# A change to a kernel

A Trainium2 kernel in raw Bass. Each change is traced through the code before it is run; then its result is given, and at the end why.

## The inputs

The reference program's inputs, by name, type and shape:

~~~text
x: float32 [128, 128, 256]
adj: float32 [128, 128, 128]
L0_gnn_W_t: float32 [256, 256]
L0_gnn_b_t: float32 [256]
L0_gnn_W_h: float32 [256, 256]
L0_gnn_theta: float32 [256, 256]
L1_gnn_w_se: float32 [3, 256]
L1_gnn_b_se: float32 [3]
L1_gnn_conv1_w: float32 [256, 256, 1]
L1_gnn_bn1_g: float32 [256]
L1_gnn_bn1_b: float32 [256]
L1_gnn_bn1_m: float32 [256]
L1_gnn_bn1_v: float32 [256]
L1_gnn_conv2_w: float32 [256, 256, 17]
L1_gnn_bn2_g: float32 [256]
L1_gnn_bn2_b: float32 [256]
L1_gnn_bn2_m: float32 [256]
L1_gnn_bn2_v: float32 [256]
L1_gnn_w_msg: float32 [256, 256]
L1_gnn_b_msg: float32 [256]
L1_gnn_w_ih: float32 [768, 512]
L1_gnn_b_ih: float32 [768]
L1_gnn_w_hh: float32 [768, 256]
L1_gnn_b_hh: float32 [768]
~~~

## The kernel

This version passes the check below. Parts that the changes do not touch are left out, as marked.

~~~python
from contextlib import ExitStack
import numpy as np
import concourse.bass as bass
from concourse import mybir
F32 = mybir.dt.float32
F32R = mybir.dt.float32r
ALU = mybir.AluOpType
ACT = mybir.ActivationFunctionType
P = 128
D = 256
KD = D // P
EPS = 1e-5
TAPS = 17
L = P + TAPS // 2
SLOTS = L // 2
REST = (L - P) // 2
CW = 64
CHUNKS = D // CW
def reached(eng, sem, count):
    if isinstance(count, int) and count <= 0:
        return
    eng.wait_ge(sem, count)
def pipeline(eng, units, stages, step, peeled=0, unroll=2):
    first = max(stages, peeled)
# ... lines 25 to 43 left out
def phase_a(nc, G, x_n, x_t, adj_t, w0, b_t, masks, x1_t, taps, taps_s, dft_w, w_spec, w_c1, bn1, dft_f, keep, s_spec):
# ... lines 45 to 47 left out
    RING = 4
# ... lines 49 to 53 left out
    with ExitStack() as ctx:
        def sb(name, shape, dt=F32):
            return ctx.enter_context(nc.sbuf_tensor("a_" + name, shape, dt))
        def sem(name):
            return ctx.enter_context(nc.semaphore("a_" + name))
# ... lines 59 to 70 left out
        mk = sb("mk", [P, 5])
        c_raw = sb("c_raw", [P, KD, D])
        c_scaled = sb("c_scaled", [P, KD, D])
        bn = sb("bn", [P, 4, KD])
# ... lines 75 to 86 left out
        at = sb("at", [P, RING, 2, P])
# ... lines 88 to 125 left out
        s_wh = sem("weights_high")
        s_wl = sem("weights_low")
# ... lines 128 to 235 left out
        def _(act):
# ... lines 237 to 242 left out
            def step(i, n, k, live):
# ... lines 244 to 254 left out
                def spectra_out(q, c):
                    at_step = q % 16
                    half, first = at_step // 8, at_step % 8 * 8 + 2 * c
# ... lines 258 to 260 left out
                    nc.scalar.activation(spec[:, half, :, first:first + 2], ps_w[:, 0:GW].rearrange("p (d j) -> p d j", j=2),
                                         ACT.Copy).then_inc(s_gw, 1)
                if i == pairs - 2:
                    act.wait_ge(s_cw, 48)
                    nc.scalar.activation(f[:, 0], f_raw[:, :], ACT.Copy).then_inc(s_ch, 1)
                    nc.scalar.activation(ones_kept, ones0[:, :], ACT.Copy)
                if i == pairs + 4:
                    act.wait_ge(s_bc, 1)
                    nc.scalar.activation(shift_h[:, :], ps_shift, ACT.Copy).then_inc(s_ch, 1)
                if i == pairs + 5:
                    act.wait_ge(s_cn, 9)
                    nc.scalar.activation(c_h, c_scaled[:, :, :], ACT.Copy).then_inc(s_ch, 1)
# ... lines 273 to 280 left out
                if live(1):
# ... lines 282 to 285 left out
                    nc.scalar.activation(xh[:, v], xt[:, r], ACT.Copy).then_inc(s_xh, 1)
                if ahead(7):
                    spectra_out(t - 7, 3)
                if live(1):
# ... lines 290 to 292 left out
                    nc.scalar.activation(ah[:, v], at[:, r], ACT.Copy).then_inc(s_ah, 1)
# ... lines 294 to 297 left out
                if ahead(1) and tn % TB == 1:
# ... lines 299 to 301 left out
                    nc.scalar.activation(th[:, :], tr[:, :], ACT.Copy).then_inc(s_th, 1)
                if live(2):
                    f_high(1)
                    reached(act, s_mix, p2 - 1)
                    nc.scalar.activation(het[:, u], ps_hh[:, 2 * u:2 * u + 2, D:2 * D], ACT.Copy).then_inc(s_het, 1)
                if ahead(6):
                    spectra_out(t - 6, 1)
                if live(7):
# ... lines 310 to 312 left out
                    nc.scalar.activation(x1t[:, v], ps_t[:, :, :], ACT.Copy).then_inc(s_x1t, 1)
# ... lines 314 to 320 left out
        def _(pool):
# ... lines 322 to 328 left out
            def step(i, n, k, live):
# ... lines 330 to 344 left out
                if live(1):
# ... lines 346 to 348 left out
                    nc.gpsimd.tensor_tensor(xl[:, v], xt[:, (n - 1) % RING], xh[:, v].bitcast(F32), ALU.subtract).then_inc(s_xl, 1)
# ... lines 350 to 355 left out
                if live(1):
# ... lines 357 to 359 left out
                    nc.gpsimd.tensor_tensor(al[:, v], at[:, (n - 1) % RING], ah[:, v].bitcast(F32), ALU.subtract).then_inc(s_al, 1)
            written_out(pairs, STAGES, step, UNROLL, LEAD)
        @block.vector
        def _(dve):
            dve.wait_ge(s_k, 4)
            dve.wait_ge(s_wh, 3)
            nc.vector.tensor_tensor(w_lo[:, :, :], w_raw[:, :, :], w_hi[:, :, :].bitcast(F32), ALU.subtract).then_inc(s_wl, 1)
            nc.vector.scalar_tensor_tensor(dw[:, :], dw_hi[:, :].bitcast(F32), mk[0:ROWS, 3:4], dw_raw[:, :],
                                           ALU.mult, ALU.add).then_inc(s_wl, 1)
            nc.vector.tensor_tensor(bt_l[:, :], bt_raw[:, :], bt_hr[:, :].bitcast(F32), ALU.subtract).then_inc(s_wl, 1)
            nc.vector.tensor_scalar(bt_h[:, :], bt_hr[:, :].bitcast(F32), mk[:, 0:1], None, ALU.mult).then_inc(s_wl, 1)
            dve.wait_ge(s_wl, 4)
            for b in range(2):
                nc.vector.scalar_tensor_tensor(bt_rows[:, b], bt_l[:, :], mk[:, 1:2], bt_h[:, :], ALU.mult, ALU.add).then_inc(s_wl, 1)
            def step(i, n, k, live):
# ... lines 375 to 379 left out
                if i == pairs - 3:
                    dve.wait_ge(s_cw, 48)
                    nc.vector.tensor_scalar(ve[:, :], bn[:, 3], EPS, None, ALU.add).then_inc(s_cn, 1)
                if i == pairs:
                    dve.wait_ge(s_rs, 1)
                    nc.vector.tensor_tensor(scale[:, :], bn[:, 0], rs[:, :], ALU.mult).then_inc(s_cn, 1)
                    dve.wait_ge(s_cn, 2)
                    nc.vector.tensor_tensor(mscale[:, :], bn[:, 2], scale[:, :], ALU.mult).then_inc(s_cn, 1)
# ... lines 388 to 390 left out
                    nc.vector.tensor_tensor(shift[:, :], bn[:, 1], mscale[:, :], ALU.subtract).then_inc(s_cn, 1)
# ... lines 392 to 396 left out
                    nc.vector.tensor_tensor(f[:, 1], f_raw[:, :], f[:, 0].bitcast(F32), ALU.subtract).then_inc(s_cl, 1)
                if i == pairs + 4:
                    dve.wait_ge(s_ch, 2)
                    nc.vector.tensor_tensor(shift_l[:, :], ps_shift, shift_h[:, :].bitcast(F32), ALU.subtract).then_inc(s_cn, 1)
# ... lines 401 to 403 left out
                    nc.vector.tensor_scalar(shift_m[:, :], shift_h[:, :].bitcast(F32), mk[:, 0:1], None, ALU.mult).then_inc(s_cn, 1)
                if i == pairs + 5:
                    dve.wait_ge(s_cn, 10)
                    for b in range(2):
                        nc.vector.scalar_tensor_tensor(shift_rows[:, b], shift_l[:, :], mk[:, 1:2], shift_m[:, :], ALU.mult, ALU.add).then_inc(s_cl, 1)
                    dve.wait_ge(s_ch, 3)
                    nc.vector.tensor_tensor(c_l, c_scaled[:, :, :], c_h.bitcast(F32), ALU.subtract).then_inc(s_cl, 1)
# ... lines 411 to 414 left out
                if live(5):
# ... lines 416 to 423 left out
                    dve.wait_ge(s_wh, 3)
# ... lines 425 to 463 left out
                if ahead(1) and tn % TB == 1:
# ... lines 465 to 467 left out
                    nc.vector.tensor_tensor(tl[:, :], tr[:, :], th[:, :].bitcast(F32), ALU.subtract).then_inc(s_tl, 1)
            written_out(pairs, STAGES, step, UNROLL, LEAD)
        @block.tensor
        def _(pe):
            pe.wait_ge(s_wl, 6)
            pe.wait_ge(s_wh, 4)
# ... lines 474 to 550 left out
def phase_spectrum(nc, G, x1_t, keep, x_spec, s_spec, w, w_spec, s_w):
    B = 2
    T = B * P
    units = G // B
    RING = 4
    stored = 4 * KD * CHUNKS // 2
    with ExitStack() as ctx:
        def sb(name, shape, dt=F32):
            return ctx.enter_context(nc.sbuf_tensor("s_" + name, shape, dt))
        def sem(name):
            return ctx.enter_context(nc.semaphore("s_" + name))
# ... lines 562 to 567 left out
        rest = sb("rest", [P, B, KD, L])
# ... lines 569 to 578 left out
        s_xs = sem("spectrum_summed")
        block = ctx.enter_context(nc.Block())
        @block.sync
        def _(sp):
            def step(i, u, k, live):
                if live(0):
                    reached(sp, s_xl, i - RING + 1)
                    sp.dma_start(x[:, u], x1_t[:, :, bass.ts(i, T)]).then_inc(s_x[u], 16)
# ... lines 587 to 592 left out
        def _(pool):
            def step(i, u, k, live):
                if live(1):
# ... lines 596 to 598 left out
                    nc.gpsimd.tensor_tensor(xl[:, (u - 1) % 2], x[:, r], xh[:, (u - 1) % 2].bitcast(F32), ALU.subtract).then_inc(s_xl, 1)
            pipeline(pool, units, 5, step, unroll=RING)
        @block.scalar
        def _(act):
            def step(i, u, k, live):
                if live(4):
                    p = i - 4
                    for b in range(B):
                        reached(act, s_f, B * p + b + 1)
                        reached(act, s_xs, B * (p - 1) + b + 1)
                        nc.scalar.activation(rest[:, b], ps_f[:, b, :, L:2 * L], ACT.Copy).then_inc(s_fr, 1)
                if live(1):
# ... lines 611 to 614 left out
                    nc.scalar.activation(xh[:, (u - 1) % 2], x[:, r], ACT.Copy).then_inc(s_xh, 1)
# ... lines 616 to 622 left out
        def _(dve):
            def step(i, u, k, live):
                if live(4):
# ... lines 626 to 629 left out
                    for b in range(B):
                        reached(dve, s_fr, B * p + b + 1)
                        nc.vector.tensor_tensor(x_spec.rearrange("p c s r g -> p g c (s r)")[:, bass.ds(B * p + b, 1)].rearrange("p o c d -> p (o c) d"),
                                                ps_f[:, b, :, 0:L], rest[:, b], ALU.add).then_inc(s_xs, 1)
                if live(2):
# ... lines 635 to 637 left out
                    nc.vector.scalar_tensor_tensor(hl[:, u % 2], ps_c[:, r], 0.0, hh[:, u % 2].bitcast(F32), ALU.max, ALU.subtract).then_inc(s_hl, 1)
# ... lines 639 to 665 left out
def phase_product(nc, G, x_spec, w, w_spec, y_spec, y_rest, keep, s_w):
    BUFS = 4
    SPLIT = 3
    with ExitStack() as ctx:
        def sb(name, shape, dt=F32):
            return ctx.enter_context(nc.sbuf_tensor("m_" + name, shape, dt))
        def sem(name):
            return ctx.enter_context(nc.semaphore("m_" + name))
# ... lines 674 to 677 left out
        yh, yl = (keep[:, n * 4 * D:(n + 1) * 4 * D].rearrange("p (b r d) -> p b r d", b=2, r=2).bitcast(F32R) for n in range(2))
        ps = ctx.enter_context(nc.psum_tensor("m_ps", [P, BUFS, 2, 2, D], F32))
        s_hi = sem("x_then_filters_high")
        s_wl = sem("filters_low")
# ... lines 682 to 684 left out
        s_yh = sem("rest_high")
        s_yl = sem("rest_low")
# ... lines 687 to 697 left out
        def _(sp):
            def step(i, u, k, live):
# ... lines 700 to 702 left out
                if live(7):
                    s = i - 7
                    if is_rest(s):
                        reached(sp, s_yl, s + 1)
                        for part, rows in enumerate((yh, yl)):
                            sp.dma_start(y_rest[part, :, 2 * s:2 * s + 2], rows[:, s % 2].bitcast(F32)).then_inc(s_rest[s % 2], 16)
                    else:
                        reached(sp, s_ys, s)
                        sp.dma_start(y_spec[bass.ds(2 * s - 2 * REST, 2)].rearrange("d g c -> g d c"), place(s)).then_inc(s_out, 16)
# ... lines 712 to 716 left out
        def _(act):
            def step(i, u, k, live):
                if live(1):
# ... lines 720 to 723 left out
                    nc.scalar.activation(xh[:, v], x_spec[:, :, bass.ds(s, 1)].rearrange("p c o r g -> p c (o r) g"), ACT.Copy).then_inc(s_hi, 1)
                    reached(act, s_w[b], (at_block * (UNROLL // (2 * PAIRS)) + n // (2 * PAIRS) + 1) * 16)
                    nc.scalar.activation(wh[:, v], w[:, b, :, :, n % 2], ACT.Copy).then_inc(s_hi, 1)
                if live(3):
                    s, b = i - 3, (u - 3) % BUFS
                    if not is_rest(s):
                        act.wait_ge(s_yl, REST - 1)
                    reached(act, s_m, s + 1)
                    nc.scalar.activation(place(s), ps[:, b, 0], ACT.Copy).then_inc(s_yc, 1)
                if live(3) and is_rest(i - 3):
# ... lines 734 to 737 left out
                    nc.scalar.activation(yh[:, s % 2], place(s), ACT.Copy).then_inc(s_yh, 1)
            pipeline(act, SLOTS, STAGES, step, unroll=UNROLL)
        @block.vector
        def _(dve):
            def step(i, u, k, live):
                if live(1):
# ... lines 744 to 749 left out
                    nc.vector.tensor_tensor(wl[:, v], w[:, n // 2 % PAIRS, :, :, n % 2], wh[:, v].bitcast(F32), ALU.subtract).then_inc(s_wl, 1)
                if live(3):
                    s, b = i - 3, (u - 3) % BUFS
                    if not (isinstance(s, int) and s == 0):
                        reached(dve, s_yc, s + 1)
                        nc.vector.tensor_tensor(place(s)[:, 0], place(s)[:, 0], ps[:, b, 1, 0], ALU.subtract).then_inc(s_ys, 1)
                if live(3) and is_rest(i - 3):
                    s = i - 3
                    reached(dve, s_yh, s + 1)
                    nc.vector.tensor_tensor(yl[:, s % 2], place(s), yh[:, s % 2].bitcast(F32), ALU.subtract).then_inc(s_yl, 1)
            pipeline(dve, SLOTS, STAGES, step, unroll=UNROLL)
        @block.tensor
        def _(pe):
            def three_passes(out, part, v, filters, start, stop):
                for c in range(KD):
                    for t, (xx, ww) in enumerate(((xl, wh), (xh, wl), (xh, wh))):
                        last = nc.tensor.matmul(out.rearrange("p r (q c) -> p r q c", q=CHUNKS), xx[:, v, c, part],
# ... lines 767 to 769 left out
            def step(i, u, k, live):
                if live(2):
                    s, b, v = i - 2, (u - 2) % BUFS, (u - 2) % SPLIT
                    reached(pe, s_wl, s + 1)
                    if isinstance(s, int) and s == BUFS:
                        pe.wait_ge(s_yc, 1)
                    reached(pe, s_ys, s - BUFS)
                    re, im, both = slice(0, 1), slice(1, 2), slice(0, 2)
                    if isinstance(s, int) and s == 0:
# ... lines 779 to 785 left out
def phase_c(nc, G, x1_t, y_spec, y_rest, dft_i, dft_r, bn2, masks, adj_t, w_ih, w_hh, w_ms, b_ih, b_hh, b_msg, b_se, form, y_n):
    B = 4
    T = B * P
    groups = G // B
    MW = w_ms.shape[-1]
    NS = 3
    NR = B * 3 * 3 * NS
    with ExitStack() as ctx:
        def sb(name, shape, dt=F32):
            return ctx.enter_context(nc.sbuf_tensor("c_" + name, shape, dt))
        def sem(name):
            return ctx.enter_context(nc.semaphore("c_" + name))
        wi_h = sb("wi_h", [P, 2 * KD, 3 * D], F32R)
        wi_l = sb("wi_l", [P, 2 * KD, 3 * D], F32R)
        wh_h = sb("wh_h", [P, KD, 3 * D], F32R)
        wh_l = sb("wh_l", [P, KD, 3 * D], F32R)
        wm_h = sb("wm_h", [P, KD, MW], F32R)
        wm_l = sb("wm_l", [P, KD, MW], F32R)
        work = sb("work", [P, 9, T])
        wi_raw = work[:, 0:6].rearrange("p a t -> p (a t)").rearrange("p (c o) -> p c o", c=2 * KD)
        wh_raw = work[:, 6:9].rearrange("p a t -> p (a t)").rearrange("p (c o) -> p c o", c=KD)
        wm_raw = sb("wm_raw", [P, KD, MW])
        bi = sb("bi", [P, 3, KD])
        bh = sb("bh", [P, 3, KD])
        brz = sb("brz", [P, 2, KD])
        bsum = sb("bsum", [P, 2, KD])
        bm_row = sb("bm_row", [P, 2, D])
        bs_row = sb("bs_row", [P, 2, NS])
        fm = sb("fm", [NR, B])
        ident = sb("ident", [P, P])
        neg_half = sb("neg_half", [P, B])
        x1 = sb("x1", [P, 2, KD, T])
        xg = sb("xg", [P, 2, KD, T])
        di_raw = sb("di_raw", [P, P])
        di = sb("di", [P, 2, P], F32R)
        RR = 3 * B * 2 * REST
        dr = sb("dr", [RR, T], F32R)
        bn = sb("bn", [P, 4, KD])
# ... lines 824 to 827 left out
        shift2 = sb("shift2", [P, KD])
        mk = sb("mk", [P, 5])
        yf = sb("yf", [P, 2, B, D])
        yr = sb("yr", [RR, 2, D], F32R)
        yh = sb("yh", [P, B, D], F32R)
        yl = sb("yl", [P, B, D], F32R)
        xs = sb("xs", [P, KD, T])
        t2 = sb("t2", [P, KD, T])
        at = sb("at", [P, 2, B, P])
        xh = sb("xh", [P, 2, KD, T], F32R)
        xl = sb("xl", [P, 2, KD, T], F32R)
        ch = sb("ch", [P, 2, KD, T], F32R)
        cl = sb("cl", [P, 2, KD, T], F32R)
# ... lines 841 to 852 left out
        nh = sb("nh", [P, 2, KD, T], F32R)
        nl = sb("nl", [P, 2, KD, T], F32R)
        tr, rr, hn, npre, nn, tz, xa, nb = (work[:, n] for n in range(8))
        yt = sb("yt", [P, KD, T])
# ... lines 857 to 863 left out
        dr_raw = yo[0:RR, 0:2].rearrange("p b d -> p (b d)")
        dr_h = yo[0:RR, 2:4].rearrange("p b d -> p (b d)").bitcast(F32R)
        ps_g = ctx.enter_context(nc.psum_tensor("c_ps_g", [P, 3, T], F32))
        ps_s = ctx.enter_context(nc.psum_tensor("c_ps_s", [P, T], F32))
        ps_m = ctx.enter_context(nc.psum_tensor("c_ps_m", [P, 2, T], F32))
        ps_y = ctx.enter_context(nc.psum_tensor("c_ps_y", [P, B, D], F32))
        s_w = sem("message_weights_loaded")
        s_wg = [sem("w_hh_loaded"), sem("w_ih_loaded")]
        s_b = sem("biases_loaded")
        s_wh = sem("weights_high")
        s_wl = sem("weights_low")
        s_c = sem("constants")
        s_c1 = sem("constants_first_step")
        s_k = sem("constants_set")
        s_x = [sem("x1_loaded0"), sem("x1_loaded1")]
        s_at = [sem("adj_loaded0"), sem("adj_loaded1")]
        s_xg = [sem("x1_again_loaded0"), sem("x1_again_loaded1")]
        s_yf = [sem("y_spectrum_loaded0"), sem("y_spectrum_loaded1")]
        s_yr = [sem("y_rest_loaded0"), sem("y_rest_loaded1")]
        s_k2 = sem("conv2_constants_loaded")
        s_dh = sem("inverse_transform_high")
        s_dl = sem("inverse_transform_low")
        s_n2c = sem("conv2_normalisation")
        s_rs2 = sem("conv2_rsqrt")
        s_yh = sem("y_high")
        s_yl = sem("y_low")
        s_inv = sem("inverse_transformed")
        s_t2 = sem("conv2_residual_added")
        s_xs = sem("x1_shifted")
# ... lines 893 to 939 left out
        def loaded(eng, sems, per_group, g, u):
            reached(eng, sems[u], (g + (2 - u)) * (8 * per_group))
# ... lines 942 to 976 stand in the diff
                    sp.dma_start(y_n[:, bass.ts(g, B * D)].rearrange("p (b d) -> p b d", b=B), yo[:, :, :]).then_inc(s_out, 16)
            pipeline(sp, groups, 5, step)
# ... lines 979 to 981 left out
        def _(act):
            act.wait_ge(s_w, 16)
            nc.scalar.activation(wm_h[:, :, :], wm_raw[:, :, :], ACT.Copy).then_inc(s_wh, 1)
            def r_tanh(g, j):
                reached(act, s_gr, 2 * g + j + 1)
                reached(act, s_rr, 2 * g + j)
                nc.scalar.activation(tr[:, :], ps_g[:, R_BANK[j], :], ACT.Tanh, bias=brz[:, 0, j:j + 1], scale=0.5).then_inc(s_tr, 1)
# ... lines 989 to 992 left out
            def z_tanh(g, j):
                reached(act, s_gz, 2 * g + j + 1)
                reached(act, s_nb, 2 * g + j)
                nc.scalar.activation(tz[:, :], ps_g[:, Z_BANK[j], :], ACT.Tanh, bias=brz[:, 1, j:j + 1], scale=0.5).then_inc(s_tz, 1)
            def xconv_high(g, v, j):
# ... lines 998 to 1014 stand in the diff
                if live(4):
                    go = i - 4
                    reached(act, s_sh, go + 1)
                    reached(act, s_out, 16 * go)
                    for b in range(B):
                        nc.scalar.activation(yo[:, b], ps_y[:, b], ACT.Identity, bias=shift[:, b:b + 1],
# ... lines 1021 to 1031 stand in the diff
                    nc.scalar.activation(left_t[:, :], ps_s[0:NR, 0:P], ACT.Copy).then_inc(s_lrs, 1)
                    reached(act, s_mpre, 2 * ga + 2)
                    reached(act, s_nm, KD * ga)
# ... lines 1035 to 1040 stand in the diff
                    nc.scalar.activation(ea[:, :, :], ps_s[:, :].rearrange("p (b m) -> p b m", b=B), ACT.Exp).then_inc(s_ea, 1)
                    reached(act, s_aa, ga + 1)
# ... lines 1043 to 1049 stand in the diff
                    r_tanh(gg, 1)
                if live(2):
                    reached(act, s_nl, ga)
                    for j in range(KD):
                        reached(act, s_nm, KD * ga + j + 1)
                        nc.scalar.activation(nsum[:, j], ps_sums[j][:, :, P:2 * P], ACT.Copy).then_inc(s_n2, 1)
                    reached(act, s_ns, KD * ga + KD)
                    reached(act, s_gz, 2 * ga - 2)
                    nc.scalar.activation(nh[:, v], nsum.rearrange("p j b n -> p j (b n)"), ACT.Copy).then_inc(s_nh, 1)
# ... lines 1059 to 1063 left out
                    z_tanh(gg, 1)
                if live(1):
                    g, w = i - 1, 1 - u
# ... lines 1067 to 1075 stand in the diff
            nc.gpsimd.memset(ident[:, :], 0.0).then_inc(s_k, 1)
            nc.gpsimd.memset(neg_half[:, :], -0.5).then_inc(s_k, 1)
            nc.gpsimd.memset(left[:, :, 1:3, 0:NS].bitcast(F32), 1.0).then_inc(s_k, 1)
# ... lines 1079 to 1084 left out
            pool.wait_ge(s_n2c, 1)
# ... lines 1086 to 1092 left out
            pipeline(pool, groups, 5, step)
        @block.vector
        def _(dve):
            dve.wait_ge(s_wh, 1)
            nc.vector.tensor_tensor(wm_l[:, :, :], wm_raw[:, :, :], wm_h[:, :, :].bitcast(F32), ALU.subtract).then_inc(s_wl, 1)
            def constants():
                dve.wait_ge(s_b, 112)
                nc.vector.tensor_tensor(bsum[:, :, :], bi[:, 0:2, :], bh[:, 0:2, :], ALU.add).then_inc(s_c1, 1)
                dve.wait_ge(s_c1, 1)
                nc.vector.tensor_scalar(brz[:, :, :], bsum[:, :, :], 0.5, None, ALU.mult).then_inc(s_c, 1)
            def conv2_constants():
                dve.wait_ge(s_k2, 64)
                nc.vector.tensor_scalar(ve2[:, :], bn[:, 3], EPS, None, ALU.add).then_inc(s_n2c, 1)
                dve.wait_ge(s_rs2, 1)
                nc.vector.tensor_tensor(scale2[:, :], bn[:, 0], rs2[:, :], ALU.mult).then_inc(s_n2c, 1)
                dve.wait_ge(s_n2c, 2)
                nc.vector.tensor_tensor(mscale2[:, :], bn[:, 2], scale2[:, :], ALU.mult).then_inc(s_n2c, 1)
                dve.wait_ge(s_n2c, 3)
                nc.vector.tensor_tensor(shift2[:, :], bn[:, 1], mscale2[:, :], ALU.subtract).then_inc(s_n2c, 1)
                dve.wait_ge(s_dh, 2)
                nc.vector.tensor_tensor(di[:, 1], di_raw[:, :], di[:, 0].bitcast(F32), ALU.subtract).then_inc(s_dl, 1)
                nc.vector.scalar_tensor_tensor(dr[:, :], dr_h[:, :].bitcast(F32), mk[0:RR, 4:5], dr_raw[:, :],
                                               ALU.mult, ALU.add).then_inc(s_dl, 1)
                dve.wait_ge(s_n2c, 4)
            def xconv(g, j):
                n = KD * g + j
                halves = ps_inv.rearrange("p b s n -> p s b n")
                reached(dve, s_inv, n + 1)
                reached(dve, s_xs, n + 1)
                reached(dve, s_ch, KD * (g - 1) + j + 1)
                reached(dve, s_cl, KD * (g - 1) + j + 1)
                nc.vector.scalar_tensor_tensor(t2[:, j].rearrange("p (b n) -> p b n", b=B), halves[:, 0], scale2[:, j:j + 1],
                                               xs[:, j].rearrange("p (b n) -> p b n", b=B), ALU.mult, ALU.add).then_inc(s_t2, 1)
                reached(dve, s_t2, 2 * n + 1)
                nc.vector.scalar_tensor_tensor(t2[:, j].rearrange("p (b n) -> p b n", b=B), halves[:, 1], scale2[:, j:j + 1],
                                               t2[:, j].rearrange("p (b n) -> p b n", b=B), ALU.mult, ALU.add).then_inc(s_t2, 1)
            def xconv_low(g, v, j):
                reached(dve, s_ch, KD * g + j + 1)
                reached(dve, s_gz, 2 * g - 2)
                nc.vector.scalar_tensor_tensor(cl[:, v, j], t2[:, j], 0.0, ch[:, v, j].bitcast(F32), ALU.max, ALU.subtract).then_inc(s_cl, 1)
            def r_and_hn(g, j):
# ... lines 1134 to 1140 left out
                nc.vector.scalar_tensor_tensor(hn[:, :], ps_g[:, HN_BANK[j], :], bh[:, 2, j:j + 1], rr[:, :],
                                               ALU.add, ALU.mult).then_inc(s_hn, 1)
            def n_argument(g, j):
# ... lines 1144 to 1147 left out
                nc.vector.scalar_tensor_tensor(npre[:, :], ps_g[:, IN_BANK[j], :], bi[:, 2, j:j + 1], hn[:, :],
                                               ALU.add, ALU.add).then_inc(s_np, 1)
            def result(g, w, j):
# ... lines 1151 to 1153 left out
                loaded(dve, s_xg, 1, g, w)
                nc.vector.scalar_tensor_tensor(xa, tz, 3.0, xg[:, w, j], ALU.add, ALU.mult).then_inc(s_xa, 1)
                reached(dve, s_nn, n + 1)
                nc.vector.scalar_tensor_tensor(nb, tz, 1.0, nn, ALU.subtract, ALU.mult).then_inc(s_nb, 1)
                reached(dve, s_nb, n + 1)
                reached(dve, s_y, g)
                nc.vector.tensor_tensor(yt[:, j], xa, nb, ALU.subtract).then_inc(s_yt, 1)
            def numbers(g, h):
                reached(dve, s_m, 2 * g + h + 1)
                nc.vector.tensor_tensor(sv[:, 2 * h:2 * h + 2, 1], ps_m[:, :, D:D + NS], bs_row[:, :, :], ALU.add).then_inc(s_sv, 1)
            def messages(g, h):
                if h == 0:
                    reached(dve, s_ml, g)
                nc.vector.tensor_tensor(mpre[:, 2 * h:2 * h + 2], ps_m[:, :, 0:D], bm_row[:, :, :], ALU.add).then_inc(s_mpre, 1)
            def sides(g):
# ... lines 1169 to 1176 left out
                for copy in (0, 2):
                    nc.vector.tensor_copy(apart[:, :, copy, 0:3:2], sv[:, :, :, :]).then_inc(s_sv, 1)
                reached(dve, s_sv, 8 * g + 4)
# ... lines 1180 to 1195 stand in the diff
                    reached(dve, s_sh, go)
                    reached(dve, s_y, go + 1)
                    for b in range(B):
                        last = nc.vector.bn_stats(stats[:, b], ps_y[:, b])
                    last.then_inc(s_bn, 1)
                    dve.wait_ge(s_b, 112)
                    reached(dve, s_bn, go + 1)
                    for b in range(B):
                        last = nc.vector.bn_aggr(mv[:, b], stats[:, b])
                    last.then_inc(s_mv, 1)
                    reached(dve, s_mv, go + 1)
                    nc.vector.tensor_scalar(var_eps[:, :], mv[:, :, 1], 4 * EPS, None, ALU.add).then_inc(s_ve, 1)
# ... lines 1208 to 1217 left out
                if live(2):
                    numbers(ga, 1)
                    sides(ga)
# ... lines 1221 to 1228 stand in the diff
                if live(3):
                    result(gg, w, 0)
                if live(2):
                    reached(dve, s_ea, ga + 1)
                    loaded(dve, s_at, 1, ga, v)
                    reached(dve, s_al, ga)
                    nc.vector.tensor_tensor(aa[:, :, :], ea[:, :, :], at[:, v], ALU.mult).then_inc(s_aa, 1)
                    xconv(ga, 0)
# ... lines 1237 to 1243 stand in the diff
                    r_and_hn(gg, 1)
                if live(2):
                    for j in range(KD):
# ... lines 1247 to 1250 left out
                if live(2):
                    reached(dve, s_nh, ga + 1)
                    nc.vector.tensor_tensor(nl[:, v], nsum.rearrange("p j b n -> p j (b n)"), nh[:, v].bitcast(F32), ALU.subtract).then_inc(s_nl, 1)
                    xconv(ga, 1)
                    xconv_low(ga, v, 1)
                if live(3):
                    result(gg, w, 1)
                if live(1):
# ... lines 1259 to 1267 stand in the diff
            pe.wait_ge(s_wl, 1)
            pe.wait_ge(s_k, 7)
            def products(out, terms):
                passes = [q for sh, sl, mh_, ml_ in terms for q in ((sl, mh_), (sh, ml_), (sh, mh_))]
                for n, (stationary, moving) in enumerate(passes):
                    last = nc.tensor.matmul(out, stationary, moving, start=(n == 0), stop=(n == len(passes) - 1))
                return last
            def gate(bank, v, which, j, own, inputs, sums_of=None, ahead_of_last=None):
                cols = slice(which * D + j * P, which * D + j * P + P)
                out = ps_g[:, bank, :]
                terms = []
                if own:
                    terms.append(((lambda k: wh_h[:, k, cols]), (lambda k: wh_l[:, k, cols]), xh, xl, None))
# ... lines 1281 to 1284 left out
                for n, (w_high, w_low, high, low, made) in enumerate(terms):
# ... lines 1286 to 1294 left out
            def inverse(v, j):
                cols = slice(j * P, j * P + P)
                for h in range(2):
                    for b in range(2 * h, 2 * h + 2):
                        nc.tensor.matmul(ps_inv[:, b], yh[:, b, cols], di[:, :, :], start=(b % 2 == 0), stop=False)
                        nc.tensor.matmul(ps_inv[:, b, 0], yl[:, b, cols], di[:, 0], start=False, stop=False)
                    last = nc.tensor.matmul(ps_inv[:, 2 * h:2 * h + 2, 0], yr[:, v, cols],
                                            dr[:, h * D:h * D + D].rearrange("p (b n) -> p b n", b=2), start=False, stop=True)
                last.then_inc(s_inv, 1)
# ... lines 1304 to 1311 stand in the diff
                    reached(pe, s_np, 2 * g)
                    gate(R_BANK[0], w, 0, 0, True, True, g).then_inc(s_gr, 1)
                    reached(pe, s_tz, 2 * g)
# ... lines 1315 to 1324 left out
                def messages(h):
                    for b in range(2 * h, 2 * h + 2):
                        cols = slice(b * P, b * P + P)
# ... lines 1328 to 1336 left out
                if live(2):
                    reached(pe, s_xl, ga + 1)
                    reached(pe, s_t2, 2 * KD * ga)
# ... lines 1340 to 1347 left out
                    reached(pe, s_tr, 2 * g + 1)
                    gate(Z_BANK[0], w, 1, 0, True, True, None, sides if live(2) else None).then_inc(s_gz, 1)
# ... lines 1350 to 1355 stand in the diff
                    inverse(v, 0)
                    reached(pe, s_lrs, 2 * ga + 2)
# ... lines 1358 to 1363 left out
                if live(2):
                    reached(pe, s_al, ga + 1)
                    reached(pe, s_ml, ga + 1)
                    reached(pe, s_t2, 2 * (KD * ga + 1))
# ... lines 1368 to 1384 left out
def similarity_factors():
    rows = np.zeros((4, 3, 9, 4), np.float32)
    for b in range(4):
        rows[b, :, 0:6, b], rows[b, :, 6:9, b] = 1.0, 2.0
    return rows.reshape(-1, 4)
def masks():
# ... lines 1391 to 1401 left out
def transforms():
# ... lines 1403 to 1407 left out
    back = 2.0 / L * spectrum(np.arange(P)).T
# ... lines 1409 to 1414 left out
def kernel(**inputs):
# ... lines 1416 to 1419 left out
    G = x.shape[0]
    def tiles(w):
        return w.T.reshape(-1, P, w.shape[0]).transpose(1, 0, 2)
    def vector(b, parts):
        return b.reshape(parts, KD, P).transpose(2, 0, 1)
    def bn(layer):
        return vector(np.concatenate([a[f"L1_gnn_bn{layer}_{v}"] for v in "gbmv"]), 4)
    nodes, taps, back, over = transforms()
    laid_out = {
        "x_n": x.transpose(1, 0, 2).reshape(P, G * D),
        "x_t": x.transpose(2, 0, 1).reshape(KD, P, G * P).transpose(1, 0, 2),
        "adj_t": adj.transpose(2, 0, 1).reshape(P, G * P),
# ... lines 1432 to 1435 left out
        "bn1": bn(1),
        "bn2": bn(2),
        "masks": masks(),
        "dft_f": nodes,
        "dft_w": taps,
        "dft_i": back,
        "dft_r": over,
        "w_ih": tiles(a["L1_gnn_w_ih"]),
        "w_hh": tiles(a["L1_gnn_w_hh"]),
        "w_ms": tiles(np.concatenate([a["L1_gnn_w_msg"], a["L1_gnn_w_se"], np.zeros((1, D), np.float32)], 0)),
        "b_ih": vector(a["L1_gnn_b_ih"], 3),
        "b_hh": vector(a["L1_gnn_b_hh"], 3),
        "b_msg": a["L1_gnn_b_msg"],
        "b_se": a["L1_gnn_b_se"],
        "form": similarity_factors(),
# ... lines 1451 to 1456 left out
    x1_t = nc.dram_tensor("x1_t", (P, KD, G * P), F32, kind="Internal").ap()
    taps_s = nc.dram_tensor("taps_s", (16, 3, 2 * TAPS * 2048), F32, kind="Internal").ap()
    w_spec = nc.dram_tensor("w_spec", (KD * CHUNKS, P, L, CW), F32, kind="Internal").ap()
    y_spec = nc.dram_tensor("y_spec", (P, G, D), F32, kind="Internal").ap()
    y_rest = nc.dram_tensor("y_rest", (2, G, 2 * REST, D), F32, kind="Internal").ap()
    y_n = nc.dram_tensor("out_y", (P, G * D), F32, kind="ExternalOutput").ap()
    with ExitStack() as ctx:
        keep = ctx.enter_context(nc.sbuf_tensor("keep", [P, 8 * D], F32))
# ... lines 1465 to 1476 left out
~~~

## The check

Each version is built for the chip and then run in the instruction-level simulator with its race detector on. The run must end, and the outputs must be finite and agree with the reference within bounds. A version can fail by a data race, a semaphore race, a deadlock, NaN or inf, wrong values, a read of memory that it has not written, or a refusal by the build. The simulator fills memory that was never written with NaN and refuses most reads of bytes that still belong to an earlier tile.

## Change 1, to the kernel above

~~~diff
--- before.py
+++ after.py
@@ -942,35 +942,50 @@
         @block.sync
         def _(sp):
             sp.dma_start(wm_raw[:, :, :], w_ms).then_inc(s_w, 16)
-            def rest():
+            def adjacency(g, v):
+                sp.dma_start(at[:, v], adj_t[:, bass.ts(g, T)].rearrange("p (b m) -> p b m", b=B)).then_inc(s_at[v], 16)
+            def y_of(g, v):
+                sp.dma_start(yf[:, v], y_spec[:, bass.ts(g, B)]).then_inc(s_yf[v], 16)
+            def y_rest_of(g, v):
+                for row, part in enumerate((0, 1, 0)):
+                    rows = slice(row * (RR // 3), (row + 1) * (RR // 3))
+                    sp.dma_start(yr[rows, v].bitcast(F32), y_rest[part, bass.ts(g, B)].rearrange("g d c -> (g d) c")).then_inc(s_yr[v], 16)
+            def x_again(g, u):
+                sp.dma_start(xg[:, u], x1_t[:, :, bass.ts(g, T)]).then_inc(s_xg[u], 16)
+            def first_group():
+                for dst, src in ((bs_row[:, 0, :], b_se.partition_broadcast(P)), (bs_row[:, 1, :], b_se.partition_broadcast(P)),
+                                 (bm_row[:, 0, :], b_msg.partition_broadcast(P)), (bm_row[:, 1, :], b_msg.partition_broadcast(P))):
+                    sp.dma_start(dst, src).then_inc(s_b, 16)
+                y_of(0, 0)
                 for dst, src in ((di_raw[:, :], dft_i), (dr_raw[:, :], dft_r), (bn[:, :, :], bn2), (mk[:, :], masks)):
                     sp.dma_start(dst, src).then_inc(s_k2, 16)
-                for dst, src in ((bs_row[:, 0, :], b_se.partition_broadcast(P)), (bs_row[:, 1, :], b_se.partition_broadcast(P)), (fm[:, :], form),
-                                 (bm_row[:, 0, :], b_msg.partition_broadcast(P)), (bm_row[:, 1, :], b_msg.partition_broadcast(P)), (bi[:, :, :], b_ih), (bh[:, :, :], b_hh)):
-                    sp.dma_start(dst, src).then_inc(s_b, 16)
-                for n, (dst, src) in enumerate(((wh_raw[:, :, :], w_hh), (wi_raw[:, :, :], w_ih))):
-                    sp.dma_start(dst, src).then_inc(s_wg[n], 16)
+                sp.dma_start(fm[:, :], form).then_inc(s_b, 16)
+                y_rest_of(0, 0)
+                adjacency(0, 0)
+                x_again(0, 0)
+                sp.dma_start(wh_raw[:, :, :], w_hh).then_inc(s_wg[0], 16)
+                sp.dma_start(bi[:, :, :], b_ih).then_inc(s_b, 16)
+                sp.dma_start(bh[:, :, :], b_hh).then_inc(s_b, 16)
+                sp.dma_start(wi_raw[:, :, :], w_ih).then_inc(s_wg[1], 16)
             def step(i, u, k, live):
                 if live(0):
                     g = i
                     reached(sp, s_xl, g - 1)
                     sp.dma_start(x1[:, u], x1_t[:, :, bass.ts(g, T)]).then_inc(s_x[u], 16)
                     if isinstance(i, int) and i == 0:
-                        rest()
-                if live(1):
+                        first_group()
+                if live(1) and not (isinstance(i, int) and i == 1):
                     g, v = i - 1, 1 - u
                     reached(sp, s_aa, g - 1)
-                    sp.dma_start(at[:, v], adj_t[:, bass.ts(g, T)].rearrange("p (b m) -> p b m", b=B)).then_inc(s_at[v], 16)
+                    adjacency(g, v)
                     reached(sp, s_yl, g - 1)
-                    sp.dma_start(yf[:, v], y_spec[:, bass.ts(g, B)]).then_inc(s_yf[v], 16)
+                    y_of(g, v)
                     reached(sp, s_inv, KD * (g - 1))
-                    for row, part in enumerate((0, 1, 0)):
-                        rows = slice(row * (RR // 3), (row + 1) * (RR // 3))
-                        sp.dma_start(yr[rows, v].bitcast(F32), y_rest[part, bass.ts(g, B)].rearrange("g d c -> (g d) c")).then_inc(s_yr[v], 16)
-                if live(2):
+                    y_rest_of(g, v)
+                if live(2) and not (isinstance(i, int) and i == 2):
                     g = i - 2
                     reached(sp, s_xa, 2 * g - 2)
-                    sp.dma_start(xg[:, u], x1_t[:, :, bass.ts(g, T)]).then_inc(s_xg[u], 16)
+                    x_again(g, u)
                 if live(4):
                     g = i - 4
                     reached(sp, s_yo, B * g + B)
@@ -998,17 +1013,20 @@
                 reached(act, s_t2, 2 * (KD * g + j + 1))
                 reached(act, s_gz, 2 * g - 2)
                 nc.scalar.activation(ch[:, v, j], t2[:, j], ACT.Relu).then_inc(s_ch, 1)
+            def x_shifted(g, v):
+                loaded(act, s_xg, 1, g, v)
+                reached(act, s_t2, 2 * KD * g)
+                for j in range(KD):
+                    nc.scalar.activation(xs[:, j], xg[:, v, j], ACT.Identity, bias=shift2[:, j:j + 1]).then_inc(s_xs, 1)
+            def y_high(g, w):
+                loaded(act, s_yf, 1, g, w)
+                reached(act, s_inv, KD * g)
+                nc.scalar.activation(yh[:, :, :], yf[:, w], ACT.Copy).then_inc(s_yh, 1)
             def step(i, u, k, live):
                 ga, v = i - 2, u
                 gg = i - 3
-                if isinstance(i, int) and i == 1:
-                    act.wait_ge(s_k2, 64)
-                    nc.scalar.activation(di[:, 0], di_raw[:, :], ACT.Copy).then_inc(s_dh, 1)
-                    nc.scalar.activation(dr_h[:, :], dr_raw[:, :], ACT.Copy).then_inc(s_dh, 1)
-                    act.wait_ge(s_n2c, 4)
-                if isinstance(i, int) and i == 2:
-                    act.wait_ge(s_wg[0], 16)
-                    nc.scalar.activation(wh_h[:, :, :], wh_raw[:, :, :], ACT.Copy).then_inc(s_wh, 1)
+                first = isinstance(i, int) and i == 2
+                if isinstance(i, int) and i == 3:
                     act.wait_ge(s_c, 1)
                 if live(3):
                     r_tanh(gg, 0)
@@ -1021,11 +1039,13 @@
                                              scale=rstd[:, b:b + 1]).then_inc(s_yo, 1)
                 if live(3):
                     n_tanh(gg, 0)
-                if live(2):
-                    loaded(act, s_xg, 1, ga, v)
-                    reached(act, s_t2, 2 * KD * ga)
-                    for j in range(KD):
-                        nc.scalar.activation(xs[:, j], xg[:, v, j], ACT.Identity, bias=shift2[:, j:j + 1]).then_inc(s_xs, 1)
+                if live(2) and not first:
+                    x_shifted(ga, v)
+                if first:
+                    act.wait_ge(s_k2, 64)
+                    nc.scalar.activation(di[:, 0], di_raw[:, :], ACT.Copy).then_inc(s_dh, 1)
+                    nc.scalar.activation(dr_h[:, :], dr_raw[:, :], ACT.Copy).then_inc(s_dh, 1)
+                    y_high(0, 0)
                 if live(2):
                     reached(act, s_lt, ga + 1)
                     reached(act, s_d, ga)
@@ -1035,6 +1055,9 @@
                     nc.scalar.activation(mh[:, :, :], mpre[:, :, :], ACT.Relu).then_inc(s_mh, 1)
                 if live(3):
                     z_tanh(gg, 0)
+                if first:
+                    act.wait_ge(s_n2c, 4)
+                    x_shifted(ga, v)
                 if live(2):
                     reached(act, s_d, ga + 1)
                     reached(act, s_aa, ga)
@@ -1043,7 +1066,9 @@
                     reached(act, s_nm, KD * ga)
                     nc.scalar.activation(ah, aa[:, :, :], ACT.Copy).then_inc(s_ah, 1)
                     xconv_high(ga, v, 0)
-                if isinstance(i, int) and i == 2:
+                if first:
+                    act.wait_ge(s_wg[0], 16)
+                    nc.scalar.activation(wh_h[:, :, :], wh_raw[:, :, :], ACT.Copy).then_inc(s_wh, 1)
                     act.wait_ge(s_wg[1], 16)
                     nc.scalar.activation(wi_h[:, :, :], wi_raw[:, :, :], ACT.Copy).then_inc(s_wh, 1)
                 if live(3):
@@ -1067,9 +1092,8 @@
                     loaded(act, s_x, 1, g, w)
                     reached(act, s_gz, 2 * g - 2)
                     nc.scalar.activation(xh[:, w], x1[:, w], ACT.Copy).then_inc(s_xh, 1)
-                    loaded(act, s_yf, 1, g, w)
-                    reached(act, s_inv, KD * g)
-                    nc.scalar.activation(yh[:, :, :], yf[:, w], ACT.Copy).then_inc(s_yh, 1)
+                    if not (isinstance(i, int) and i == 1):
+                        y_high(g, w)
             pipeline(act, groups, 5, step)
         @block.gpsimd
         def _(pool):
@@ -1180,16 +1204,17 @@
                 nc.vector.tensor_tensor(left[:, :, 0, NS:3 * NS], both, left[:, :, 1, NS:3 * NS].bitcast(F32), ALU.subtract).then_inc(s_sv, 1)
                 reached(dve, s_sv, 8 * g + 7)
                 nc.vector.tensor_copy(apart[:, :, 1, 0:3:2], left[:, :, 0, NS:3 * NS].bitcast(F32).rearrange("p b (k n) -> p b k n", n=NS)).then_inc(s_sv, 1)
+            def y_low(g, w):
+                reached(dve, s_yh, g + 1)
+                reached(dve, s_inv, KD * g)
+                nc.vector.tensor_tensor(yl[:, :, :], yf[:, w], yh[:, :, :].bitcast(F32), ALU.subtract).then_inc(s_yl, 1)
             def step(i, u, k, live):
                 ga, v = i - 2, u
                 gg, go = i - 3, i - 4
                 w = 1 - u
-                if isinstance(i, int) and i == 1:
-                    conv2_constants()
-                if isinstance(i, int) and i == 2:
-                    constants()
-                    dve.wait_ge(s_wh, 2)
-                    nc.vector.tensor_tensor(wh_l[:, :, :], wh_raw[:, :, :], wh_h[:, :, :].bitcast(F32), ALU.subtract).then_inc(s_wl, 1)
+                first = isinstance(i, int) and i == 2
+                if first:
+                    dve.wait_ge(s_b, 64)
                 if live(3):
                     r_and_hn(gg, 0)
                 if live(4):
@@ -1221,8 +1246,13 @@
                     messages(ga, 1)
                     reached(dve, s_lt, ga + 1)
                     reached(dve, s_d, ga)
+                    if first:
+                        dve.wait_ge(s_b, 80)
                     nc.vector.tensor_tensor(right_t[:, :, :], ps_g[0:NR, 2, 0:P].rearrange("p (o n) -> p o n", o=1).to_broadcast([NR, B, P]),
                                             fm.rearrange("p (b o) -> p b o", o=1).to_broadcast([NR, B, P]), ALU.mult).then_inc(s_lrs, 1)
+                    if first:
+                        conv2_constants()
+                        y_low(0, 0)
                     reached(dve, s_mh, ga + 1)
                     nc.vector.scalar_tensor_tensor(ml[:, :, :], mpre[:, :, :], 0.0, mh[:, :, :].bitcast(F32),
                                                    ALU.max, ALU.subtract).then_inc(s_ml, 1)
@@ -1237,7 +1267,10 @@
                     reached(dve, s_ah, ga + 1)
                     nc.vector.tensor_tensor(al, aa[:, :, :], ah.bitcast(F32), ALU.subtract).then_inc(s_al, 1)
                     xconv_low(ga, v, 0)
-                if isinstance(i, int) and i == 2:
+                if first:
+                    constants()
+                    dve.wait_ge(s_wh, 2)
+                    nc.vector.tensor_tensor(wh_l[:, :, :], wh_raw[:, :, :], wh_h[:, :, :].bitcast(F32), ALU.subtract).then_inc(s_wl, 1)
                     dve.wait_ge(s_wh, 3)
                     nc.vector.tensor_tensor(wi_l[:, :, :], wi_raw[:, :, :], wi_h[:, :, :].bitcast(F32), ALU.subtract).then_inc(s_wl, 1)
                 if live(3):
@@ -1259,9 +1292,8 @@
                     g = i - 1
                     reached(dve, s_xh, g + 1)
                     nc.vector.tensor_tensor(xl[:, w], x1[:, w], xh[:, w].bitcast(F32), ALU.subtract).then_inc(s_xl, 1)
-                    reached(dve, s_yh, g + 1)
-                    reached(dve, s_inv, KD * g)
-                    nc.vector.tensor_tensor(yl[:, :, :], yf[:, w], yh[:, :, :].bitcast(F32), ALU.subtract).then_inc(s_yl, 1)
+                    if not (isinstance(i, int) and i == 1):
+                        y_low(g, w)
             pipeline(dve, groups, 5, step)
         @block.tensor
         def _(pe):
@@ -1304,8 +1336,6 @@
             def step(i, u, k, live):
                 ga, v = i - 2, u
                 g, w = i - 3, 1 - u
-                if isinstance(i, int) and i == 2:
-                    pe.wait_ge(s_dl, 2)
                 if isinstance(i, int) and i == 3:
                     pe.wait_ge(s_wl, 3)
                 if live(3):
@@ -1350,6 +1380,8 @@
                 elif live(2):
                     sides()
                 if live(2):
+                    if isinstance(i, int) and i == 2:
+                        pe.wait_ge(s_dl, 2)
                     reached(pe, s_yl, ga + 1)
                     loaded(pe, s_yr, 3, ga, v)
                     reached(pe, s_mpre, 2 * ga + 2)
~~~

### Trace

1. Hunks in order, phase_c only.
- sync: `rest()` becomes `first_group()`. Loads run in the order bs_row x2, bm_row x2 (s_b), yf slot 0, s_k2's four, fm (s_b), yr slot 0, at slot 0, xg slot 0, wh_raw, bi and bh (s_b), wi_raw. Group-0 loads leave steps 1 and 2.
- scalar helpers: `x_shifted`, `y_high`; di/dr_h, wh_h and the s_c wait move.
- scalar step: xs for group 0 after `z_tanh`; di[:,0], dr_h and yh for group 0 ahead of left_t.
- scalar: `act.wait_ge(s_n2c, 4)` moves; wh_h now just before wi_h; yh skipped at i=1.
- vector: `y_low`; `dve.wait_ge(s_b, 64)` at i=2; `dve.wait_ge(s_b, 80)` before right_t; conv2_constants and y_low(0,0) after right_t; constants and wh_l before wi_l; yl skipped at i=1.
- tensor: `pe.wait_ge(s_dl, 2)` moves to just before the inverse transform.

2. Counts of the moved loads. `loaded` gives (g + 2 - u) * 8 * per_group. Group 0, slot 0: 16 for yf, at and xg, 48 for yr with three copies. Group 1, slot 1: (1+1)*8 = 16, the first load on semaphore 1. Group 2, slot 0: 32. In step() at i=1 `live(1)` is skipped, at i=2 it issues g=1 into v=1; at i=3 g=2 into v=0 with `reached(sp, s_aa, 1)`, `reached(sp, s_yl, 1)` and `reached(sp, s_inv, 2)`. xg: g=1 at i=3, u=1; g=2 at i=4, u=0, behind s_xa >= 2. Slots and counts agree with the readers, and a middle trip such as g=3 keeps the old waits. DRAM sources x1_t, y_spec and y_rest were already read from this block, with only the issue position earlier.

3. Can the new order on scalar and vector deadlock at i=2? Scalar: s_k2 64, dh=1,2, yh=1, then s_lt and left_t, s_mpre 2 and mh, then s_n2c 4, xs. Vector: s_b 64, the numbers and messages, `reached(dve, s_lt, 1)`, s_b 80, right_t, then conv2_constants: ve2 (n2c=1), s_rs2 from the pool after `pool.wait_ge(s_n2c, 1)`, n2c 2, 3, 4, with s_dh 2 already given by scalar. y_low waits s_yh 1, already given; ml waits s_mh, which needs s_mpre 2, issued by `messages(ga, 1)` before. No printed cycle. The pool's lines after its wait are left out; none of the printed steps before ve2 names a pool product.

4. Does PE get its inputs? The di and dr passes raise s_dl to 2 in conv2_constants, s_yl to 1 in y_low. PE's two waits stand before `inverse(v, 0)`. The sides products that vector needs for s_lt lie ahead of them in PE's stream, in `sides()`. s_inv then releases xconv, which also waits s_xs, given after scalar's s_n2c 4 wait. This chain closes.

5. Weights. wh_h raises s_wh to 2 and wi_h to 3; vector waits 2, then 3, with wh_l and wi_l raising s_wl to 2 and 3; PE waits 3 at i=3. wh_raw and wi_raw lie in `work`. The printed users of tr, rr, hn, npre, tz and xa act only under live(3), after wi_l on vector; scalar's first tr write at i=3 follows s_c and the PE gate, which follows s_wl 3. dr_raw and dr_h share yo; yo's first write is at live(4), after s_dl. brz is ready before `act.wait_ge(s_c, 1)` at i=3.

6. s_b: who can satisfy each wait? Seven DMAs each add 16: bs_row 0, bs_row 1, bm_row 0, bm_row 1, fm, bi, bh; total 112. Before the change the printed waits asked for 112, all seven, so no subset could meet them. Now `dve.wait_ge(s_b, 64)` is meant to mean the first four, and `dve.wait_ge(s_b, 80)` the first five.

7. Does anything keep fm, bi and bh from adding to s_b before the first four land? In `first_group` no `sp.wait_ge` stands between the seven; the sync engine issues all of them and goes on. The wait 64 on vector does not feed back to sync before fm, bi or bh. Thus all seven can be in flight when the counter is near 64. The Trainium skill's DMA page says that completion is not FIFO per issuing engine and that an early completion of a later DMA can fill the count of an earlier one: with two in flight sharing a semaphore, a partial wait can pass before the first has landed. For example, 48 from three row loads plus 16 from fm reads 64 while bm_row[:, 1] is not written; or bi's 16 stands in for fm's at 80.

8. Could another wait order the same bytes anyway? Vector reads bs_row in `numbers` and bm_row in `messages`, fm in right_t. Their loads increment nothing but s_b, and the only s_b waits before those reads are 64 and 80. Other semaphores crossed earlier (s_m, s_lt) are not raised by these loads. So the question stays open in the code: the waits can be met by different increments.

9. Neighbouring semaphores for comparison. s_k2 is still waited at 64, its full total of four DMAs. s_wg uses one semaphore each for wh_raw and wi_raw, both loaded from the same queue; the yf, yr, at and xg loads use one semaphore per slot and wait for whole slot totals. s_b is the only one with a threshold below the sum in flight. The later `dve.wait_ge(s_b, 112)` and the one in constants() are full totals and sound.

10. Weighing. The slot counts, the dependency chain of step i=2, and the aliasing of work and yo close. The fault is s_b: thresholds 64 and 80 with up to 112 outstanding and unordered. It is present on every schedule as an ambiguous wait, whatever the actual timing, and is met at vector's first act in step 2. A detector would likely name it as a semaphore race before any stale bs_row, bm_row or fm read shows. The forecast is a semaphore race; the remaining doubt is whether same-queue DMAs are treated as ordered by the detector.

Verdict before the run: it fails with a semaphore race (chance of passing: 12 in 100).

### Result

The version failed with a semaphore race.

~~~text
SemaphoreRace: DVE (I-13743) waits for semaphore $186 c_biases_loaded >= 64, which can be met by SP (I-12939) (incremented it to 16), SP (I-12940) (incremented it to 32), SP (I-12941) (incremented it to 48), SP (I-12942) (incremented it to 64) and also by SP (I-12940) (incremented it to 32), SP (I-12941) (incremented it to 48), SP (I-12942) (incremented it to 64), SP (I-12948) (incremented it to 80): on hardware the wait may pass after either.
~~~

## Trying a fix

Step 7 found it: DVE's I-13743 waits for $186 at 64; SP's I-12939 to I-12942 are the four row loads and I-12948 is fm. Ordering fm after a full 64, and bi and bh after a full 80, also mends the 80 wait and leaves 112 intact.

~~~diff
--- before.py
+++ after.py
@@ -960,4 +960,5 @@
                 for dst, src in ((di_raw[:, :], dft_i), (dr_raw[:, :], dft_r), (bn[:, :, :], bn2), (mk[:, :], masks)):
                     sp.dma_start(dst, src).then_inc(s_k2, 16)
+                sp.wait_ge(s_b, 64)
                 sp.dma_start(fm[:, :], form).then_inc(s_b, 16)
                 y_rest_of(0, 0)
@@ -965,4 +966,5 @@
                 x_again(0, 0)
                 sp.dma_start(wh_raw[:, :, :], w_hh).then_inc(s_wg[0], 16)
+                sp.wait_ge(s_b, 80)
                 sp.dma_start(bi[:, :, :], b_ih).then_inc(s_b, 16)
                 sp.dma_start(bh[:, :, :], b_hh).then_inc(s_b, 16)
~~~

When SP waits for 64, only the four row loads have been issued on s_b; at its wait for 80, only those and fm. Later increments therefore follow every increment that DVE's waits count. Both SP waits depend on SP's own loads, so they close no cycle, and no total or semaphore is added. The remaining risk is a second fault in the moved work of step 2, whose pool lines are left out. Chance of passing: 87 in 100.

The patched version passed the check.

The run confirms that both waits on `s_b` pass the check; the patched version was not run on a chip. The patch cures the fault but orders more than needed. SP stops at each wait, so `y_rest_of(0, 0)`, `adjacency(0, 0)` and `wi_raw` are also held back. Separate semaphores for `fm` and for `bi` with `bh` would keep that overlap, but `dve.wait_ge(s_b, 80)` and both waits for 112 would then have to be rewritten (not run). Neither added wait was tested alone.

## Why change 1 failed

For a wait for at least a count of DMA increments, a DMA increment outside that count is safe only when it is ordered after the wait or after the increments counted. Issue order on one queue gives neither: the Trainium skill's DMA page says that completion is not FIFO per issuing engine. Before the change each printed wait asked for the full 112. On a chip a wait met early could let vector read stale `bs_row`, `bm_row` or `fm` bytes (not run).

The trace in hindsight. The forecast was right. Step 7 decided it, with step 6 supplying the counts. The example in step 7 leaves out `bm_row[:, 1]`, whereas the message's second set leaves out the first `bs_row` load; both are cases of one rule.

The result settles the doubt in step 10: the checker does not treat DMAs of one queue as ordered for this wait. Step 3 rests on left-out pool lines and step 4 on the left-out body of `sides()`. The patched version keeps the order of work on scalar, vector and tensor and passed, so no deadlock arose there in the simulator.

To carry over. When a change splits one full-total wait on a semaphore shared by several DMAs into earlier, smaller thresholds, check whether any later load on that semaphore can already be in flight. Each threshold must equal the sum of all loads on it, save those ordered after the wait or after the increments that it counts.
